# A change to a kernel

A Trainium2 kernel in raw Bass. Each change is traced through the code before it is run; then its result is given, and at the end why.

## The inputs

From the reference program:

~~~python
kernel_name = 'mk_gnn_preln_d4_gnn_r16_a83d61'
~~~

The reference program's inputs, by name, type and shape:

~~~text
x: float32 [3125, 128]
src: int32 [50000]
dst: int32 [50000]
edge_weight: float32 [50000]
L0_gnn_W0: float32 [128, 64]
L0_gnn_b0: float32 [64]
L0_gnn_W1: float32 [128, 64]
L0_gnn_b1: float32 [64]
L0_gnn_fc0: float32 [64, 1]
L0_gnn_bf0: float32 [1]
L0_gnn_fc1: float32 [64, 1]
L0_gnn_bf1: float32 [1]
L1_gnn_W_lin: float32 [128, 128]
L1_gnn_b_lin: float32 [128]
L1_gnn_W_att: float32 [256, 4]
L1_gnn_b_att: float32 [4]
L2_gnn_Wq1: float32 [128, 512]
L2_gnn_bq1: float32 [512]
L2_gnn_Wk1: float32 [128, 512]
L2_gnn_bk1: float32 [512]
L2_gnn_Wv1: float32 [128, 512]
L2_gnn_bv1: float32 [512]
L2_gnn_Ws1: float32 [128, 512]
L2_gnn_bs1: float32 [512]
L2_gnn_Wq2: float32 [512, 256]
L2_gnn_bq2: float32 [256]
L2_gnn_Wk2: float32 [512, 256]
L2_gnn_bk2: float32 [256]
L2_gnn_Wv2: float32 [512, 256]
L2_gnn_bv2: float32 [256]
L2_gnn_Ws2: float32 [512, 128]
L2_gnn_bs2: float32 [128]
L3_gnn_ln_gamma: float32 [128]
L3_gnn_ln_beta: float32 [128]
L3_gnn_W: float32 [128, 256]
L3_gnn_b: float32 [128]
~~~

## The kernel

This version passes the check below. Parts that the changes do not touch are left out, as marked.

~~~python
import concourse.bass as bass
from concourse import mybir
from contextlib import ExitStack
class Steps:
    def __init__(self, eng, sem, i, per, first=0):
        self.eng, self.sem, self.start, self.per, self.n = eng, sem, i * per + first, per, 0
    def did(self, ins):
        self.n += 1
        ins.then_inc(self.sem, 1)
    def link(self, ins):
        self.did(ins)
        self.eng.wait_ge(self.sem, self.start + self.n)
    def end(self):
        assert self.n == self.per, (self.n, self.per)
def gnn_stack(nc, a, out):
# ... lines 16 to 19 left out
    P, F = 128, 128
# ... lines 21 to 24 left out
    NP = NB * P
    J = 400
# ... lines 27 to 32 left out
    U = S4 * HU
# ... lines 34 to 38 left out
    CH = NB // CB
    CN = CB * P
    BIG = float(2.0 ** 120)
    NG = J // HU
    NS = 5
# ... lines 44 to 49 left out
    assert 0 < EP <= P and P * JM + EP * HU == E and CH * CB == NB and NG % NS == 0 and NG % 2 == 0 and G * U >= (E + NB * (P - 1)) // P
    ctx = ExitStack()
    with ctx:
# ... lines 53 to 64 left out
        t_v0 = dram("t_v0", [NP, F])
        t_v1 = dram("t_v1", [NP, 65])
        t_xl = dram("t_xl", [NP, 140])
        t_h2 = dram("t_h2", [NP, F])
        t_kv = dram("t_kv", [NP, 512])
        t_h3 = dram("t_h3", [NP, F])
# ... lines 71 to 73 left out
        acc = sb("acc", [P, NB, 512])
# ... lines 75 to 101 left out
        accf = acc[:, :, :].rearrange("p a b -> p (a b)")
        bigf = big[:, :, :].rearrange("p a b -> p (a b)")
        ring = carve(0, [U, F])
        ring140 = carve(0, [U, 140])
# ... lines 106 to 178 left out
        sc_idx = sb("sc_idx", [P, NS * HU], i32)
        sc_rec = [sb("sc_rec_s", [P, NS * HU, RW[0]]), sb("sc_rec_d", [P, NS * HU, RW[1]])]
# ... lines 181 to 212 left out
        psum_blocks = psf[:, 0:NP].rearrange("p (b f) -> p b f", f=P)
# ... lines 214 to 277 left out
        s_sc = [sem(f"scattered{k}") for k in range(NS)]
        s_cp = sem("scatter_slots_filled")
        s_scd = sem("scatter_order_done")
        s_gate = sem("gate")
        s_rec = sem("rec_back")
# ... lines 283 to 300 left out
        for stage, per in (("n0", NLN), ("n4", 2)):
# ... lines 302 to 306 left out
        def ph(name):
            if name not in made:
                made[name] = sem(name)
            return made[name]
        rounds = {n: r for r, n in enumerate(("L0h1", "L0h2", "L1C", "L2A", "L2D", "L3"))}
        rel_rounds = {n: r for r, n in enumerate(("L1", "L1C", "L2A", "L2D"))}
        EARLIER = {"L0h2": 1, "L3": 2, "L2D": 1}
        SHARED = {"L0h1": "sum", "L0h2": "sum", "L3": "sum", "L2A": "dot", "L2D": "dot"}
        HALVES = G * S4
        RING = {"L0h2": 0, "L1C": HALVES, "L2A": 2 * HALVES, "L2C": 3 * HALVES, "L2D": 4 * HALVES + XH, "L2F": 5 * HALVES + XH}
        CLOSED = {"L0h1": 1, "L0h2": 2, "L1C": 3, "L2F": 4, "L3": 5}
        KEPT = {"L0h1": 1, "L1C": 2, "L2C": 3}
        SCORED = {"L1": 1, "L2A": 2, "L2D": 3}
        BANKS = [range(b, min(b + 4, NB)) for b in range(0, NB, 4)]
        NBK = len(BANKS)
        TURNED = {"n0": 0, "n1": CH + 1, "n2": CH + NBK + 2, "n3": 2 * CH + NBK + 3, "n4": 3 * CH + NBK + 4}
        ROOTS = {"n0": 0, "statistics": CH}
        NORMED = {"n1": 0, "n2": NB, "n3": 2 * NB, "n3b": 3 * NB}
        VARS = {"n1": 0, "n2": 1, "n3": 2, "n3b": 3}
        HT = {"n0": 0, "n1": CH, "n2": CH + NBK, "n3b": 2 * CH + NBK, "n4": 3 * CH + NBK}
        MM = {"n0": 0, "n1": CH + 1, "n3": CH + NBK + 1, "n4": 2 * CH + NBK + 1}
        STORED = {"n0": 0, "n2": CH + 1, "n2b": 2 * CH + 2}
        FILLED = {"n2": 0, "n2b": CH, "n3": 2 * CH}
        ROWS = {"n0": 0, "n2": 16 * CH, "n2b": 32 * CH, "n3": 48 * CH}
        FREE = {"n2": 1, "n2b": 2, "n3": 3}
        ROOTD = float(F) ** -0.5
        SORTED = {"keys_ready": 1, "degrees": 2, "bases": 3, "ends": 4}
        SENT = [NG // NS - (h == NS - 1) for h in range(NS)]
        VALUES = [2 * SENT[g] * HU * 16 + CB * 16 for g in range(NS)]
        assert NS == CH
# ... lines 337 to 347 left out
        def copied(i, h):
            return (2 * (NG // 2) if h < 2 else 2 * G) * 16 + (i + 1) * 16
# ... lines 350 to 384 left out
        def _(sp):
# ... lines 386 to 394 left out
            def key_rows(o):
                sp.wait_ge(ph("keyT_written"), 16 * o + 16)
                with sp.Fori(0, NG // 2) as i:
                    for s in (0, 1):
                        sp.wait_ge(ph("key_rows_used"), o * NG + i * 2 + s + 1)
# ... lines 400 to 417 left out
                   (wk1, a["L2_gnn_Wk1"]), (w3, a["L3_gnn_W"]), (wq1[:, :], a["L2_gnn_Wq1"]), (wv1[:, :], a["L2_gnn_Wv1"]), (ws1[:, :], a["L2_gnn_Ws1"]),
                   (rows3[:, 0, :], a["L3_gnn_ln_gamma"].partition_broadcast(P)),
                   (rows3[:, 1, :], a["L3_gnn_ln_beta"].partition_broadcast(P)),
                   (rows3[:, 2, :], a["L3_gnn_b"].partition_broadcast(P)),
                   (rows3[:, 3, :], a["L1_gnn_b_lin"].partition_broadcast(P))]
            for h in range(4):
                wts.append((wkT[:, h, 128:129], a["L2_gnn_bk1"][h * F:(h + 1) * F].rearrange("(f a) -> f a", a=1)))
                wts.append((bq1T[:, h:h + 1], a["L2_gnn_bq1"][h * F:(h + 1) * F].rearrange("(f a) -> f a", a=1)))
                wts.append((bs1T[:, h:h + 1], a["L2_gnn_bs1"][h * F:(h + 1) * F].rearrange("(f a) -> f a", a=1)))
                for n in (h, 4 + h, 8 + h):
                    wts.append((bv4[n:n + 1, h, :], a["L2_gnn_bv1"][h * F:(h + 1) * F].rearrange("(a f) -> a f", a=1)))
            assert len(wts) == NWT
            for dst_t, w in wts:
                sp.dma_start(dst_t, w).then_inc(s_wt, 16)
            key_rows(0)
            with sp.Fori(0, CH) as i:
                sp.wait_ge(ph("n0_evac"), i + 2)
                sp.dma_start(table_rows(t_v0, i), vs).then_inc(ph("node_rows"), 16)
                sp.wait_ge(ph("node_rows"), ROWS["n0"] + i * 16 + 16)
                sp.sem_inc(ph("node_stored"), 1)
            key_rows_out(1)
            key_rows(1)
            def records_back(o):
                sp.wait_ge(s_scd, o + 1)
                sp.dma_start(rec[o][:, :, :].rearrange("p t w -> p (t w)"),
                             rec_dram[o].rearrange("(p t) w -> p (t w)", p=P)[:, 0:T * RW[o]]).then_inc(s_rec, 16)
            def rel_rows_out(o):
                sp.wait_ge(s_rele, 2 if o == 0 else 3)
                sp.dma_start(relT_dram[o].rearrange("(q r) e -> r q e", q=4), relTs[0:TQ, :, :]).then_inc(s_relw, 16)
                if o == 0:
                    sp.dma_start(dloT_dram.rearrange("(q r) e -> r q e", q=4), dloTs[0:TQ, :, :]).then_inc(s_relw, 16)
            def rel_rows(name, o):
                used = ph("rel_used")
                if name == "L1":
                    sp.sem_inc(used, 2)
                with sp.Fori(0, G) as i:
                    for h in range(S4):
                        sp.wait_ge(used, rel_rounds[name] * G * S4 + half_no(i, h) + 1)
                        rows_h = relT_dram[o][tiles_of(i, h), :].rearrange("t e -> (t e)")
                        sp.dma_start(relB[:, h % 2, :], rows_h.partition_broadcast(P)).then_inc(s_relB[h % 2], 16)
                        if name == "L1":
                            dlo_h = dloT_dram[tiles_of(i, h), :].rearrange("t e -> (t e)")
# ... lines 460 to 466 stand in the diff
            sp.wait_ge(s_relw, 32)
            rel_rows("L1", 0)
            sp.wait_ge(ph("scored"), SCORED["L1"])
            sp.dma_start(pos_dram.rearrange("(r x) f -> r (x f)", x=XR), shown[0:TQ, :, :].rearrange("p x f -> p (x f)")).then_inc(ph("pos_written"), 16)
            records_back(1)
            rel_rows_out(1)
            for g in range(NS):
                sp.wait_ge(s_sc[g], VALUES[g])
                sp.dma_start(table_rows(t_xl, g)[:, :, F:F + 12], node1[:, g * CB:(g + 1) * CB, 0:12]).then_inc(ph("xl_table"), 16)
            sp.wait_ge(s_relw, 48)
            rel_rows("L1C", 1)
            sp.wait_ge(ph("kept"), KEPT["L1C"])
            for i in range(CH):
                sp.wait_ge(ph("node_filled"), FILLED["n2"] + i + 1)
                sp.dma_start(table_rows(t_h2, i), h_all[:, i * CB:(i + 1) * CB, :]).then_inc(ph("node_rows"), 16)
                sp.wait_ge(ph("node_rows"), ROWS["n2"] + i * 16 + 16)
                sp.sem_inc(ph("node_stored"), 1)
            def rel_row_l2a(i, h):
                sp.wait_ge(ph("rel_used"), rel_rounds["L2A"] * G * S4 + half_no(i, h) + 1)
                rows_h = relT_dram[1][tiles_of(i, h), :].rearrange("t e -> (t e)")
                sp.dma_start(relB[:, h % 2, :], rows_h.partition_broadcast(P)).then_inc(s_relB[h % 2], 16)
            def rows_out(i, h):
                sp.wait_ge(s_gath[h], gathered("L2A", i))
                sp.sem_inc(s_gate, 1)
                sp.dma_start(rows_h2[:, ds((i * U + h * HU) * F, HU * F)].rearrange("p (k f) -> p k f", f=F),
                             ring[:, h * HU:(h + 1) * HU, :]).then_inc(s_rows[h], 16)
            def rows_in(i, h):
                sp.wait_ge(ph("ring_free"), RING["L2C"] + half_no(i, h) + 1)
                sp.sem_inc(s_gate, 1)
                sp.dma_start(ring[:, h * HU:(h + 1) * HU, :],
                             rows_h2[:, ds((i * U + h * HU) * F, HU * F)].rearrange("p (k f) -> p k f", f=F)).then_inc(s_rows[h], 16)
            for h in range(S4):
                rel_row_l2a(0, h)
                if h >= 2:
                    rows_out(0, h - 2)
            with sp.Fori(1, G) as i:
                for h in range(S4):
                    rel_row_l2a(i, h)
                    rows_out(*((i, h - 2) if h >= 2 else (i - 1, h + 2)))
            for h in (2, 3):
                rows_out(G - 1, h)
            for h in range(S4):
# ... lines 509 to 511 left out
            sp.wait_ge(ph("scored"), SCORED["L2A"])
# ... lines 513 to 524 left out
            for e in range(XH):
                h = e % S4
                sp.wait_ge(ph("ring_free"), RING["L2C"] + HALVES + e + 1)
                for c in (0, QU):
                    tiles = nc.values_load_multi_w_load_instructions(
                        tile_x[0:1, e * HU + c:e * HU + c + QU], engines=[mybir.EngineType.SP], min_val=0, max_val=T - 1,
                        skip_runtime_bounds_check_because="the table holds tile numbers or zero")[1]
                    for k in range(QU):
                        sp.dma_start(ring[:, h * HU + c + k, :], rows_h2[:, ds(tiles[k] * F, F)]).then_inc(s_rows[h], 16)
            for i in range(CH):
                sp.wait_ge(ph("node_filled"), FILLED["n2b"] + i + 1)
                sp.dma_start(table_rows(t_kv, i), kv[i % 2]).then_inc(ph("node_rows"), 16)
                sp.wait_ge(ph("node_rows"), ROWS["n2b"] + i * 16 + 16)
                sp.sem_inc(ph("node_stored"), 1)
            sp.wait_ge(ph("stage_free"), FREE["n2b"])
            def rel_row_l2d(i, h):
                sp.wait_ge(ph("rel_used"), rel_rounds["L2D"] * G * S4 + half_no(i, h) + 1)
                rows_h = relT_dram[1][tiles_of(i, h), :].rearrange("t e -> (t e)")
                sp.dma_start(relB[:, h % 2, :], rows_h.partition_broadcast(P)).then_inc(s_relB[h % 2], 16)
            def values_out(i, h):
                sp.wait_ge(s_gath[h], gathered("L2D", i))
# ... lines 546 to 570 left out
            for i in range(CH):
                sp.wait_ge(ph("node_filled"), FILLED["n3"] + i + 1)
                sp.dma_start(table_rows(t_h3, i), msg_all[:, i * CB:(i + 1) * CB, :]).then_inc(ph("node_rows"), 16)
# ... lines 574 to 580 left out
        def _(pool):
# ... lines 582 to 587 left out
            nc.gpsimd.iota(padb[:, JM:JE], [[1, HU]], base=T * P - EP * HU, channel_multiplier=HU, allow_small_or_imprecise_dtypes=True).then_inc(s_cst, 1)
            nc.gpsimd.memset(one_column[:, :], 1.0)
            nc.gpsimd.iota(tile_no[:, :], [[1, 4]], base=0, channel_multiplier=4, allow_small_or_imprecise_dtypes=True).then_inc(ph("tile_numbers"), 1)
            nc.gpsimd.memset(ones, 1.0).then_inc(s_cst, 1)
            pool.wait_ge(s_cst, 8)
            nc.gpsimd.affine_select(out=ident[:, :], in_=ident[:, :], compare_op=ALU.not_equal, fill=1.0,
                                    base=0, pattern=[[-1, P]], channel_multiplier=1).then_inc(s_cst, 1)
            nc.gpsimd.affine_select(out=lower, in_=lower, compare_op=ALU.is_gt, fill=0.0,
                                    base=0, pattern=[[1, P]], channel_multiplier=-1).then_inc(s_cst, 1)
            def gate(s, n):
                pool.wait_ge(s, n)
                pool.sem_inc(s_gate, 1)
            def scatter(o):
                def slots(i, h, free):
                    if free:
                        pool.wait_ge(s_sc[h], (o * SENT[h] + i) * HU * 16)
                        pool.sem_inc(s_gate, 1)
                    pool.wait_ge(ph("rows_ready"), o * NG + i * NS + h + 1)
                    pool.sem_inc(s_gate, 1)
                    j = i * NS * HU + h * HU
                    at = slice(h * HU, (h + 1) * HU)
                    nc.gpsimd.tensor_copy(sc_idx[:, at], rowI[o][:, ds(j, HU)]).then_inc(s_cp, 1)
                    nc.gpsimd.tensor_copy(sc_rec[o][:, at, :], recE[o][:, ds(j, HU), :]).then_inc(s_cp, 1)
                def send(h, ks):
                    for k in ks:
                        nc.gpsimd.indirect_dma_start(
                            rec_dram[o], bass.IndirectOffsetOnAxis(ap=sc_idx[:, h * HU + k:h * HU + k + 1], axis=0),
                            sc_rec[o][:, h * HU + k, :], None).then_inc(s_sc[h], 16)
                def group(i, h, nxt, free):
                    gate(s_cp, (o * (NG - 1) + i * NS + h) * 2 + 2)
                    send(h, range(0, QU))
                    if nxt:
                        slots(*nxt, free)
                    send(h, range(QU, HU))
                last = NG // NS - 1
                slots(0, 0, o == 1)
                for h in range(NS):
                    group(0, h, (0, h + 1) if h < NS - 1 else (1, 0), o == 1 or h == NS - 1)
                with pool.Fori(1, last) as i:
                    for h in range(NS):
                        group(i, h, (i, h + 1) if h < NS - 1 else (i + 1, 0), True)
                for h in range(NS - 1):
                    group(last, h, (last, h + 1) if h < NS - 2 else None, True)
# ... lines 631 to 637 stand in the diff
                def slots(i, h, again):
                    if again:
                        pool.wait_ge(s_gath[h], (r * G + i) * HU * 16)
                        pool.sem_inc(s_gate, 1)
                    nc.gpsimd.tensor_copy(idx_slot[:, h * HU:(h + 1) * HU],
                                          rec[o][:, tiles_of(i, h), 0].bitcast(i32)).then_inc(ph("indices"), 1)
                def fetch(h, ks):
                    for k in ks:
                        to = kv_slots(h)[:, k, :] if name == "L2D" else landing[:, h * HU + k, 0:width]
                        nc.gpsimd.indirect_dma_start(
                            to, None, table,
                            bass.IndirectOffsetOnAxis(ap=idx_slot[:, h * HU + k:h * HU + k + 1], axis=0)).then_inc(s_gath[h], 16)
                def half(i, h, nxt, again):
                    gate(ph("indices"), r * G * S4 + half_no(i, h) + 1)
                    if name in RING:
                        gate(ph("ring_free"), RING[name] + half_no(i, h) + 1)
                        if name == "L2A" and not (isinstance(i, int) and i == 0):
                            gate(s_rows[h], copied(i - 1, h))
                        if name == "L2D" and not (isinstance(i, int) and i == 0):
                            gate(s_rows[h], values_copied(i - 1, h))
                        if name == "L2D" and isinstance(i, int) and i == 0 and h >= 2:
                            gate(ph("n2b_evac"), NB + 2 + (h - 1) * HU)
                    elif not (isinstance(i, int) and i == 0):
                        gate(sig(name, "_product"), nth(name, i, h) - S4 + 3)
                    fetch(h, range(0, QU))
                    if nxt:
# ... lines 664 to 669 stand in the diff
                    for h in range(S4):
                        half(i, h, (i, h + 1) if h < S4 - 1 else (i + 1, 0), True)
                for h in range(S4):
                    half(G - 1, h, (G - 1, h + 1) if h < S4 - 1 else None, True)
# ... lines 674 to 694 stand in the diff
            gate(ph("tile_cols_kept"), 1)
            for to, c in ((picks, 0), (passed, 1)):
                for q in range(4):
                    nc.gpsimd.tensor_scalar(to[0:TQ, q, :], extra_no[0:TQ, :], tile_cols[0:TQ, c, q:q + 1], None, ALU.is_ge).then_inc(ph("extra_numbers"), 1)
            gate(ph("extra_numbers"), 9)
            nc.gpsimd.tensor_tensor(picks[0:TQ, :, :], picks[0:TQ, :, :], passed[0:TQ, :, :], ALU.subtract).then_inc(ph("picks_made"), 1)
            gate(ph("sm_carried"), 4)
            gate(ph("extras_known"), 1)
            for at, end in ((0, 1028), (1540, 2052), (2564, 3076)):
                nc.gpsimd.memset(accf[:, at:end], 0.0)
            nc.gpsimd.memset(accf[:, 7172:NB * 512], 0.0).then_inc(ph("L2C_zeroed"), 1)
            for h in range(3):
                gate(ph("sm_returned"), h + 1)
# ... lines 708 to 717 stand in the diff
            flow = Steps(dve, ph("flow"), 0, 0)
            link = flow.link
            def bc(v, n):
                return v.unsqueeze(len(v.shape)).to_broadcast(list(v.shape) + [n])
            link(V.memset(kI, NP))
            link(V.memset(oI, NP))
            link(V.memset(wF, 0.0))
            link(V.memset(fill[0], 0.0))
            link(V.memset(fill[1], 0.0))
            V.memset(bv4[:, :, :], 0.0)
            V.memset(fill[0].rearrange("p (t w) -> p t w", w=RW[0])[:, :, 1], -1.0)
            V.memset(fill[1].rearrange("p (t w) -> p t w", w=RW[1])[:, :, 1], -1.0).then_inc(s_pad, 1)
            V.memset(x[:, NFULL, :], 0.0).then_inc(s_xz, 1)
            link(V.memset(zero_s[:, :], 0.0))
            dve.wait_ge(s_cst, 10)
            link(V.tensor_scalar(flag0, pidx[:, 0:1], float(EP), None, ALU.is_ge))
            link(V.tensor_scalar(padb[:, JM:JE], padb[:, JM:JE], flag0[:, 0:1], None, ALU.mult))
            link(V.memset(padb[:, 0:JM], 0.0))
            link(V.memset(padb[:, JE:J], 0.0))
            dve.sem_inc(ph("key_rows_used"), 2)
            def keys(o):
                key = kI if o == 0 else oI
                link(V.tensor_single_scalar(tI, key, P - 1, ALU.bitwise_and))
                link(V.tensor_copy(loF[o], tI))
                dve.sem_inc(ph("sort_steps"), 1)
                link(V.tensor_single_scalar(tI, key, 7, ALU.arith_shift_right))
                link(V.tensor_copy(hiF[o], tI))
            def records_of_edges(o):
                other = oI if o == 0 else kI
                link(V.tensor_copy(recE[o][:, :, 1], loF[o]))
                link(V.tensor_copy(recE[o][:, :, 0].bitcast(i32), other))
                if o == 0:
                    link(V.tensor_copy(recE[0][:, :, 2], wF))
            def high_one_hots(o, i, s):
                return V.tensor_tensor(ohhi[:, s, :].rearrange("p (k b) -> p k b", b=NB),
                                       bc(hiF[o][:, ds(i * 2 * HU + s * HU, HU)], NB),
                                       bval[:, 0:NB].unsqueeze(1).to_broadcast([P, HU, NB]), ALU.is_equal)
            def count_tiles(o):
                with dve.Fori(0, NG // 2) as i:
                    for s in (0, 1):
                        dve.wait_ge(ph("counted"), o * NG + i * 2 + s + 1)
                        V.tensor_tensor(ohlo[:, s * HU:(s + 1) * HU, :], bc(loF[o][:, ds(i * 2 * HU + s * HU, HU)], P),
# ... lines 760 to 776 left out
                dve.wait_ge(ph("counts_kept"), (o + 1) * NG + 2)
# ... lines 778 to 788 left out
            def rows_of_edges(o):
                def low(i, s):
                    g = o * NG + i * 2 + s
                    dve.wait_ge(s_rowsB[s], (o * (NG // 2) + i + 1) * 16)
                    dve.wait_ge(ph("found"), g + 1)
                    V.tensor_scalar(ohTl[:, s, :], loB[:, s, :], pidx[:, 0:1], None, ALU.is_equal).then_inc(ph("key_rows_used"), 1)
                def high(i, s):
                    g = o * NG + i * 2 + s
# ... lines 797 to 800 left out
                def mask(i, s):
                    g = o * NG + i * 2 + s
# ... lines 803 to 805 left out
                def then(i, s):
                    g = o * NG + i * 2 + s
# ... lines 808 to 821 left out
                    V.scalar_tensor_tensor(rowI[o][:, ds(i * 2 * HU + s * HU, HU)], low_, float(TP), high_, ALU.mult, ALU.add).then_inc(ph("rows_ready"), 1)
                last = NG // 2 - 1
# ... lines 824 to 857 left out
                    m = nth(name, i, h)
                    s = h % 2
                    dve.wait_ge(sig(name, "_product"), m + 1)
                    if weighted:
                        V.tensor_copy(relw[:, s, :, 0:2], rec[o][:, tiles_of(i, h), 1:3]).then_inc(sig(name, "_weights"), 1)
                        dve.wait_ge(sig(name, "_weights"), m + 1)
                        for k in range(HU):
                            last = V.tensor_scalar(oh[:, s * HU + k, :], iota_p, relw[:, s, k, 0:1], relw[:, s, k, 1:2],
                                                   ALU.is_equal, ALU.mult)
                        last.then_inc(sig(name, "_onehot"), 1)
                    else:
                        one_hots(oh[:, s * HU:(s + 1) * HU, :], o, i, h, iota_p).then_inc(sig(name, "_onehot"), 1)
                each_half(dve, half)
            def records(o):
                dve.wait_ge(s_rec, 16 * (o + 1))
                V.tensor_copy(blk[o][:, :], mapI[o]).then_inc(s_relf, 1)
                V.tensor_copy(relF, rec[o][:, :, 1]).then_inc(s_relf, 1)
                dve.wait_ge(s_relf, o * 2 + 2)
                dve.sem_inc(ph("rel_ready"), 1)
            dve.wait_ge(ph("sources_loaded"), 32)
            keys(0)
            count_tiles(0)
            rows_of_edges(0)
            dve.wait_ge(s_x, 32)
            dve.sem_inc(ph("node_turned"), 1)
            with dve.Fori(0, CH) as i:
                s = Steps(dve, ph("node_dve"), i, NLN, DONE["n0"])
                dve.wait_ge(ph("node_turned"), TURNED["n0"] + i + 1)
                layer_norm(s, x[:, ds(i * CB, CB), :], lambda: dve.wait_ge(ph("node_root"), ROOTS["n0"] + i + 1))
                s.link(V.tensor_scalar(hs, hs, 0.0, None, ALU.max))
                s.end()
            keys(1)
            count_tiles(1)
            rows_of_edges(1)
            records(0)
            link(V.tensor_single_scalar(dI, rec[0][:, :, 0].bitcast(i32), P - 1, ALU.bitwise_and))
            link(V.tensor_copy(dloF, dI))
            dve.sem_inc(ph("dlo_ready"), 1)
            link(V.tensor_single_scalar(dI, rec[0][:, :, 0].bitcast(i32), 7, ALU.arith_shift_right))
            link(V.tensor_copy(dhiF, dI))
            dve.wait_ge(ph("node_rows"), ROWS["n0"] + 16 * CH)
            dve.wait_ge(s_rele, 2)
            link(V.tensor_copy(iota_p, iota_f[:, :]))
# ... lines 901 to 908 stand in the diff
                y, q = acc[:, :, 200:264], acc[:, :, 264:328]
                link(V.tensor_scalar(m, dg, 0.0, None, ALU.is_gt))
                link(V.tensor_tensor(t, dg, m, ALU.mult))
                link(V.tensor_scalar(r, m, -1.0, 1.0, ALU.mult, ALU.add))
                link(V.tensor_tensor(t, t, r, ALU.add))
                link(V.reciprocal(r, t))
                link(V.tensor_tensor(r, r, m, ALU.mult))
                link(V.tensor_tensor(y, agg, bc(r, 64), ALU.mult))
                link(V.tensor_tensor(y, y, brow[:, 0:1, hop * 64:hop * 64 + 64].to_broadcast([P, NB, 64]), ALU.add))
                link(V.tensor_tensor(q, y, brow[:, 1:2, hop * 64:hop * 64 + 64].to_broadcast([P, NB, 64]), ALU.mult))
                link(V.tensor_reduce(z, q, AX, ALU.add))
                dve.sem_inc(ph("l0e_sum"), 1)
                dve.wait_ge(ph("l0e_gate"), hop + 1)
                link(V.scalar_tensor_tensor(q, y, 0.0, bc(g, 64), ALU.min, ALU.mult))
                link(V.scalar_tensor_tensor(q, y, 0.0, q, ALU.max, ALU.add))
                xp = x[:, :, hop * 64:hop * 64 + 64]
                link(V.tensor_tensor(xp, xp, q, ALU.add))
            dve.wait_ge(s_w0, 128)
            encode(0, acc[:, :, 0:64], acc[:, :, 128])
            sweep_one_hots("L0h2", 0, True)
            dve.wait_ge(ph("closed"), CLOSED["L0h2"])
            encode(1, psum_blocks[:, :, 0:64], psum_blocks[:, :, 64])
            def statistics(stage, wait=None):
                for b in range(NB):
                    if wait is not None:
                        dve.wait_ge(ph("node_normed"), wait + b + 1)
                    flow.did(V.bn_stats(bst[:, b, :], (x if wait is None else h_all)[:, b, :]))
                dve.wait_ge(ph("flow"), flow.start + flow.n)
                for b in range(NB):
                    flow.did(V.bn_aggr(mean_var[:, b, :], bst[:, b, :]))
                dve.wait_ge(ph("flow"), flow.start + flow.n)
                link(V.tensor_scalar(dev, mean_var[:, :, 1], 1e-5, None, ALU.add))
                dve.sem_inc(ph("node_stats"), 1)
                dve.wait_ge(ph("node_root"), ROOTS["statistics"] + VARS[stage] + 1)
                link(V.reciprocal(inv, dev))
                link(V.scalar_tensor_tensor(shift, mean_var[:, :, 0], -1.0, inv, ALU.mult, ALU.mult))
                dve.sem_inc(ph("node_stats"), 1)
            dve.wait_ge(s_wt, NWT * 16)
            for n in range(3):
                link(V.tensor_reduce(third[:, n:n + 1], ident[0:12, 4 * n:4 * n + 4], AX, ALU.add))
            bv_all, bv_now, bv_out = bv4[:, :, :].rearrange("p h f -> p (h f)"), bv_part[0:12, :], bv12[:, :, :].rearrange("p h f -> p (h f)")
            for n in range(3):
                link(V.tensor_copy(bv_now, bv_all))
# ... lines 952 to 962 left out
            for n, bank in enumerate(BANKS):
                part = slice(bank[0], bank[-1] + 1)
                dve.wait_ge(ph("node_mm"), MM["n1"] + n + 1)
                link(V.tensor_tensor(xl[:, part, :], psum_blocks[:, part, :], rows3[:, 3:4, :].to_broadcast([P, len(bank), F]), ALU.add))
# ... lines 967 to 976 left out
            for table, values in ((node12, node1[:, :, 12:16]), (node11, node1[:, :, 0:4])):
                link(V.tensor_copy(rest, values))
                split(link, [table[:, :, c, :] for c in range(3)], rest)
# ... lines 980 to 1134 left out
            def messages_first(i, h):
                s = h % 2
                dve.wait_ge(ph("L1C_looked"), half_no(i, h) + 1)
                rel_one_hots("L1C", i, h, ohTb[:, s, :]).then_inc(ph("rel_used"), 1)
                dve.wait_ge(ph("L1C_product"), half_no(i, h) + 1)
                one_hots(oh[:, s * HU:(s + 1) * HU, :], 1, i, h).then_inc(ph("L1C_onehot"), 1)
            def messages(i, h):
                s = Steps(dve, ph("L1C_dve"), i, 5 * S4)
                s.n = 5 * h
                pl = looked_up("L1C", i, h)
                dve.wait_ge(s_gath[h], gathered("L1C", i))
                z = zE[:, h % 2, :, :]
                g = ring140[:, h * HU:(h + 1) * HU, :]
# ... lines 1148 to 1156 left out
            dve.wait_ge(ph("xl_table"), 16 + 16 * NS)
# ... lines 1158 to 1161 left out
            dve.wait_ge(ph("closed"), CLOSED["L1C"])
            link(V.tensor_tensor(x[:, :, :], x[:, :, :], psum_blocks, ALU.add))
            dve.sem_inc(ph("kept"), 1)
# ... lines 1165 to 1173 left out
            statistics("n2")
# ... lines 1175 to 1180 left out
            def scores_l2a(i, h, nxt):
# ... lines 1182 to 1184 left out
                def total(k):
                    dve.wait_ge(sig("L2A", "_multiplied"), m * HU + k + 5)
                    V.tensor_reduce(aS[:, s * HU + k, 0:2], prod[:, k % 4, 0:2 * P].rearrange("p (h c) -> p h c", h=2), AX,
                                    ALU.add).then_inc(sig("L2A", "_reduced"), 1)
                dve.wait_ge(s_gath[h], gathered("L2A", i))
                for k in range(HU):
                    dve.wait_ge(sig("L2A", "_q"), m * HU + k + 1)
                    q = ps[:, k % 4, :].rearrange("p (h c) -> p h c", h=4)
                    g = ring[:, h * HU + k, :].unsqueeze(1).to_broadcast([P, 4, F])
                    dve.wait_ge(ph("L2A_summed"), m * HU + k + 1)
                    dve.wait_ge(sig("L2A", "_reduced"), m * HU + k + 1)
                    V.tensor_tensor(prod[:, k % 4, :].rearrange("p (h c) -> p h c", h=4), q, g, ALU.mult).then_inc(sig("L2A", "_multiplied"), 1)
# ... lines 1197 to 1202 left out
                pl = looked_up("L2A", i, h)
                dve.wait_ge(ph("L2A_summed"), m * HU + HU + 4)
                dve.wait_ge(sig("L2A", "_reduced"), m * HU + HU + 4)
                V.tensor_tensor(alpha[:, tiles_of(i, h), :], aS[:, sl, :], pl, ALU.add).then_inc(sig("L2A", "_scored"), 1)
            def one_hots_l2a(i, h):
                s = h % 2
                dve.wait_ge(sig("L2A", "_looked"), half_no(i, h) + 1)
                rel_one_hots("L2A", i, h, ohTq[:, s, :])
                rel_one_hots("L2A", i, h, ohT[:, s, :]).then_inc(ph("rel_used"), 1)
# ... lines 1212 to 1218 left out
            dve.wait_ge(ph("node_stored"), STORED["n2"] + CH + 1)
# ... lines 1220 to 1223 left out
            dve.wait_ge(sig("L2A", "_scored"), G * S4 + 2)
# ... lines 1225 to 1239 left out
            def values_l2c(now, nxt):
                m, s, _, _, table, first = now
                windows = [w for c in (0, QU) for w in nc.values_load_multi_w_load_instructions(
                    table[0:1, ds(first + c, QU)], engines=[mybir.EngineType.DVE], min_val=0, max_val=(NB - 1) * 4 * PER + PER - 1,
# ... lines 1244 to 1270 left out
            dve.sem_inc(ph("kept"), 1)
# ... lines 1272 to 1274 left out
            for i in range(CH):
                for b in range(CB):
                    n = i * CB + b
                    dve.wait_ge(ph("n2b_mm"), n + 1)
                    if b == 0 and i >= 2:
                        dve.wait_ge(ph("node_stored"), STORED["n2b"] + i)
# ... lines 1281 to 1285 left out
            dve.wait_ge(ph("node_stored"), STORED["n2b"] + CH)
# ... lines 1287 to 1292 left out
            def one_hots_l2d(i, h):
                dve.wait_ge(sig("L2D", "_looked"), nth("L2D", i, h) + 1)
                rel_one_hots("L2D", i, h, ohT[:, h % 2, :]).then_inc(ph("rel_used"), 1)
            def scores_l2d(i, h, nxt):
                s = h % 2
                m = nth("L2D", i, h)
                sl = slice(s * HU, (s + 1) * HU)
                def total(k):
                    dve.wait_ge(sig("L2D", "_multiplied"), m * HU + k + 5)
                    V.tensor_reduce(aS[:, s * HU + k, 0:2], ps[:, k % 4, 0:2 * P].rearrange("p (h c) -> p h c", h=2), AX,
                                    ALU.add).then_inc(sig("L2D", "_reduced"), 1)
                dve.wait_ge(s_gath[h], gathered("L2D", i))
                for k in range(HU):
                    dve.wait_ge(sig("L2D", "_q"), m * HU + k + 1)
                    q = ps[:, k % 4, 0:2 * P]
                    V.tensor_tensor(q, q, kv_slots(h)[:, k, 0:256], ALU.mult).then_inc(sig("L2D", "_multiplied"), 1)
# ... lines 1309 to 1314 left out
                dve.wait_ge(sig("L2D", "_reduced"), m * HU + HU + 4)
                V.tensor_copy(alpha[:, tiles_of(i, h), 0:2], aS[:, sl, 0:2]).then_inc(sig("L2D", "_scored"), 1)
# ... lines 1317 to 1328 left out
            dve.wait_ge(sig("L2D", "_scored"), 2 * G * S4 + 2)
# ... lines 1330 to 1352 left out
            link(V.tensor_tensor(x[:, :, :], x[:, :, :], psum_blocks, ALU.add))
            dve.sem_inc(ph("node_turned"), 1)
            dve.sem_inc(ph("node_stored"), 1)
            statistics("n3")
            statistics("n3b", NORMED["n3"])
# ... lines 1358 to 1366 left out
            for i in range(CH):
                part = slice(i * CB, (i + 1) * CB)
                dve.wait_ge(ph("node_mm"), MM["n3"] + i + 1)
# ... lines 1370 to 1376 left out
            sweep_one_hots("L3", 1, False)
            dve.wait_ge(ph("closed"), CLOSED["L3"])
            dve.sem_inc(ph("node_turned"), 1)
            for i in range(CH):
                part = slice(i * CB, (i + 1) * CB)
                V.tensor_tensor(acc[:, part, 0:F], psum_blocks[:, part, :], bc(sums[:, part, 3], F), ALU.mult).then_inc(ph("node_dve"), 1)
# ... lines 1383 to 1388 left out
        def _(act):
            A = nc.scalar
            act.sem_inc(ph("counts_kept"), 2)
            def keep_counts(o):
                act.wait_ge(ph("keyT_turned"), o + 1)
                A.activation(loTs[0:JQ, :, :].rearrange("p q e -> p (q e)"), ps[0:JQ, 7, :], ACT.Copy).then_inc(ph("keyT_copied"), 1)
                with act.Fori(0, NG // 2) as i:
                    for s in (0, 1):
                        act.wait_ge(ph("counted"), o * NG + i * 2 + s + 3)
                        A.activation(counts[:, :, ds(i * 2 * HU + s * HU, HU)],
                                     ps[:, 4 + s, 0:HU * NB].rearrange("p (k b) -> p b k", b=NB), ACT.Copy).then_inc(ph("counts_kept"), 1)
            def high_bases(o):
                act.wait_ge(ph("sort_steps"), SORTED["bases"] + o * 4)
                with act.Fori(0, NG // 2) as i:
                    for s in (0, 1):
                        act.wait_ge(ph("found"), o * NG + i * 2 + s + 1)
# ... lines 1405 to 1410 left out
            with act.Fori(0, CH) as i:
                act.wait_ge(ph("node_dve"), DONE["n0"] + i * NLN + VAR)
                A.activation(st[:, 32:32 + CB], st[:, 24:24 + CB], ACT.Sqrt).then_inc(ph("node_root"), 1)
                act.wait_ge(ph("node_turned"), TURNED["n0"] + i + 2)
                act.wait_ge(ph("node_mm"), MM["n0"] + i + 1)
                A.activation(hT, psf[:, 0:CN], ACT.Copy).then_inc(ph("node_hT"), 1)
                act.wait_ge(ph("node_mm"), MM["n0"] + i + 2)
                act.wait_ge(ph("node_stored"), STORED["n0"] + i + 1)
# ... lines 1419 to 1491 left out
            def keep_h2(i):
                act.wait_ge(ph("node_normed"), NORMED["n2"] + (i + 1) * CB)
                act.sem_inc(ph("node_filled"), 1)
                act.wait_ge(ph("node_turned"), TURNED["n2"] + i + 2)
                A.activation(h2T[:, i * CN:(i + 1) * CN], psf[:, 0:CN], ACT.Copy).then_inc(ph("node_hT"), 1)
            root("n2")
            norm("n2", 0, h_all, ACT.Relu, x)
            for i in range(CH):
                if i + 1 < CH:
                    norm("n2", i + 1, h_all, ACT.Relu, x)
                keep_h2(i)
            def sum_heads(i, h):
                s = h % 2
                m = half_no(i, h)
                act.wait_ge(sig("L2A", "_scored"), m + 1)
                for k in range(HU):
                    act.wait_ge(sig("L2A", "_multiplied"), m * HU + k + 5)
# ... lines 1509 to 1513 left out
            act.sem_inc(sig("L2A", "_scored"), 2)
# ... lines 1515 to 1519 left out
            act.wait_ge(ph("kept"), KEPT["L2C"])
            keep_flags(0)
            for i in range(CH):
                for h in range(4):
                    act.wait_ge(ph("n2b_o"), i * 4 + h + 1)
                    at = 2048 - 1024 * (h % 2)
                    A.activation(acc[:, i * CB:(i + 1) * CB, h * P:(h + 1) * P], psf[:, at:at + CN].rearrange("p (b f) -> p b f", f=P),
# ... lines 1527 to 1543 left out
            root("n3")
            for i in range(CH):
                norm("n3", i, h_all, ACT.Relu, x)
# ... lines 1547 to 1549 left out
            for i in range(CH):
                act.wait_ge(ph("node_turned"), TURNED["n3"] + i + 2)
# ... lines 1552 to 1556 left out
        def _(pe):
            M = nc.tensor
            def count(o):
# ... lines 1560 to 1564 left out
                with pe.Fori(0, NG // 2) as i:
                    for s in (0, 1):
                        pe.wait_ge(ph("tile_keys"), o * NG + i * 2 + s + 1)
                        pe.wait_ge(ph("counts_kept"), o * NG + i * 2 + s + 1)
# ... lines 1569 to 1578 left out
            def find(o):
                def compare(i, s):
                    g = o * NG + i * 2 + s
# ... lines 1582 to 1588 left out
                def add_up(i, s):
                    g = o * NG + i * 2 + s
# ... lines 1591 to 1600 left out
                end = NG // 2 - 1
# ... lines 1602 to 1617 left out
            def sweep_sums(name, o, width, degrees=False):
# ... lines 1619 to 1621 left out
                def half(i, h):
# ... lines 1623 to 1625 left out
                    for k in range(HU):
# ... lines 1627 to 1630 left out
                        ins = M.matmul(psum_blocks[:, ds(b, 1), 0:width], oh[:, s, :], ring[:, h * HU + k, 0:width].unsqueeze(1),
# ... lines 1632 to 1647 left out
            with pe.Fori(0, CH) as i:
                pe.wait_ge(ph("node_dve"), DONE["n0"] + i * NLN + NLN)
# ... lines 1650 to 1652 left out
                pe.wait_ge(ph("node_hT"), HT["n0"] + i + 1)
# ... lines 1654 to 1672 left out
            sweep_sums("L0h1", 0, F, True)
            pe.wait_ge(ph("kept"), KEPT["L0h1"])
            sweep_sums("L0h2", 0, 65)
# ... lines 1676 to 1704 left out
            for bank in BANKS:
                pe.wait_ge(ph("node_normed"), NORMED["n1"] + bank[-1] + 1)
                for b in bank:
                    last = M.transpose(psum_blocks[:, b, :], h_all[:, b, :], ident[:, :])
                last.then_inc(ph("node_turned"), 1)
            for n, bank in enumerate(BANKS):
                pe.wait_ge(ph("node_hT"), HT["n1"] + n + 1)
                for b in bank:
                    nodes = hT_all[:, b * P:(b + 1) * P]
                    M.matmul(ps[:, 7, b * 8:(b + 1) * 8], nodes, watt[:, :], start=True, stop=True)
                    last = M.matmul(psum_blocks[:, b, :], nodes, wlin[:, :], start=True, stop=True)
# ... lines 1716 to 1783 left out
            def look_up(name, i, h, blocks, one_hots):
                pe.wait_ge(ph("rel_used"), rel_rounds[name] * G * S4 + half_no(i, h) + 3)
                pe.wait_ge(ph(name + "_read"), half_no(i, h) + 1)
                table = node12[:, :, :, :].rearrange("p b c f -> p b (c f)")
                for k in range(HU):
                    last = M.matmul(ps[:, 7, k * 12:(k + 1) * 12].unsqueeze(1), one_hots[:, h % 2, k * P:(k + 1) * P],
                                    table[:, ds(blocks[k], 1), :], start=True, stop=True)
# ... lines 1791 to 1797 left out
            for what in ("_product", "_looked"):
                pe.sem_inc(ph("L1C" + what), 2)
            pe.sem_inc(ph("L1C_read"), 1)
            open_sums(7, True)
            def look_c(i, h):
                look_up("L1C", i, h, blocks_of(1, i, h), ohTb)
            def sums_c(i, h):
# ... lines 1805 to 1808 left out
                for k in range(HU):
                    last = M.matmul(psum_blocks[:, ds(blocks[k], 1), :], oh[:, (h % 2) * HU + k, :],
                                    ring140[:, h * HU + k, 0:F].unsqueeze(1), start=False, stop=False)
# ... lines 1812 to 1816 left out
            pe.wait_ge(ph("kept"), KEPT["L1C"])
# ... lines 1818 to 1824 left out
            turn_h("n2", 0, h_all)
            for i in range(CH):
                pe.wait_ge(ph("node_hT"), HT["n2"] + i + 1)
                if i + 1 < CH:
                    turn_h("n2", i + 1, h_all)
# ... lines 1830 to 1835 left out
            pe.wait_ge(ph("stage_free"), FREE["n2"])
            pe.sem_inc(ph("L2A_read"), 1)
            pe.sem_inc(sig("L2A", "_looked"), 2)
            pe.sem_inc(ph("L2A_summed"), 4)
            pe.sem_inc(sig("L2A", "_multiplied"), 4)
            pe.sem_inc(sig("L2A", "_reduced"), 4)
            def queries_l2a(i, h):
# ... lines 1843 to 1845 left out
                pe.wait_ge(ph("rel_used"), rel_rounds["L2A"] * G * S4 + m + 3)
                for k in range(HU):
                    pe.wait_ge(sig("L2A", "_multiplied"), m * HU + k + 1)
                    M.matmul(ps[:, k % 4, :].unsqueeze(1), ohT[:, s, k * P:(k + 1) * P], big[:, ds(blocks[k], 1), :],
                             start=True, stop=True).then_inc(sig("L2A", "_q"), 1)
                look_up("L2A", i, h, blocks, ohTq)
# ... lines 1852 to 1855 left out
            def values_l2c(m, h, loaded):
                pe.wait_ge(s_rows[h], loaded)
                pe.wait_ge(ph("L2C_onehot"), m + 1)
                for k in range(HU):
                    if k % QU == 0:
                        pe.wait_ge(ph("L2C_added"), m * HU + k + QU)
                    M.matmul(ps[:, k, 0:4 * WN], ring[:, h * HU + k, :], ohw[:, h % 2, k * P:(k + 1) * P],
# ... lines 1863 to 1870 left out
            def by_heads(n, to, weights):
                for h in range(4):
                    last = M.matmul(to, acc[:, n, h * P:(h + 1) * P], weights(h), start=h == 0, stop=h == 3)
                return last
            pe.wait_ge(ph("n2b_ready"), 1)
            pe.wait_ge(ph("kept"), KEPT["L2C"])
# ... lines 1877 to 1879 left out
            for i in range(CH):
                pe.wait_ge(ph("n2b_flT"), i + 1)
                for h in range(4):
                    if h > 1:
                        pe.wait_ge(ph("n2b_h1"), i * 4 + h - 1)
                    by_nodes(2048 - 1024 * (h % 2),
                             [(wv1[:, h * P:(h + 1) * P],
                               lambda c, w: acc[:, i * CB + c // P:i * CB + (c + w) // P, h * P:(h + 1) * P]),
# ... lines 1888 to 1901 left out
            def queries_l2d(i, h):
                s = h % 2
                m = nth("L2D", i, h)
                blocks = blocks_of(1, i, h)
                pe.wait_ge(ph("rel_used"), rel_rounds["L2D"] * G * S4 + half_no(i, h) + 3)
                for k in range(HU):
                    pe.wait_ge(sig("L2D", "_reduced"), m * HU + k + 1)
                    last = M.matmul(ps[:, k % 4, 0:256].unsqueeze(1), ohT[:, s, k * P:(k + 1) * P], q2[:, ds(blocks[k], 1), :],
                                    start=True, stop=True)
                    last.then_inc(sig("L2D", "_q"), 1)
                pe.wait_ge(sig("L2D", "_q"), m * HU + HU)
                pe.sem_inc(sig("L2D", "_looked"), 1)
# ... lines 1914 to 1924 left out
            def sums_f(i, h):
# ... lines 1926 to 1929 left out
                for k in range(HU):
                    last = M.matmul(psum_blocks[:, ds(blocks[k], 1), :], ohv[:, (h % 2) * HU + k, :],
# ... lines 1932 to 1945 left out
            sweep_sums("L3", 1, F)
            def turn_sums(i):
# ... lines 1948 to 1950 left out
                for b in range(CB):
                    at = 2048 * (i % 2) + b * P
                    last = M.transpose(psf[:, at:at + P], acc[:, i * CB + b, 0:F], ident[:, :])
# ... lines 1954 to 1983 left out
~~~

## The check

Each version is built for the chip and then run in the instruction-level simulator with its race detector on. The run must end, and the outputs must be finite and agree with the reference within bounds. A version can fail by a data race, a semaphore race, a deadlock, NaN or inf, wrong values, a read of memory that it has not written, or a refusal by the build. The simulator fills memory that was never written with NaN and refuses most reads of bytes that still belong to an earlier tile.

## Change 1, to the kernel above

~~~diff
--- before.py
+++ after.py
@@ -460,7 +460,7 @@
                             sp.dma_start(dloB[:, h % 2, :], dlo_h.partition_broadcast(P)).then_inc(s_dloB[h % 2], 16)
             records_back(0)
             rel_rows_out(0)
-            sp.wait_ge(ph("kept"), KEPT["L0h1"])
+            sp.wait_ge(ph("v1_ready"), 1)
             sp.dma_start(t_v1.rearrange("(b p) f -> p b f", p=P), acc[:, :, 64:129]).then_inc(ph("v1_table"), 16)
             sp.wait_ge(ph("n1_done"), 1)
             sp.dma_start(t_xl.rearrange("(b p) f -> p b f", p=P)[:, :, 0:F], xl).then_inc(ph("xl_table"), 16)
@@ -631,7 +631,7 @@
                 for h in range(NS):
                     gate(s_sc[h], (o + 1) * SENT[h] * HU * 16)
                 pool.sem_inc(s_scd, 1)
-            def gathers(name, o, table, width, landing):
+            def gathers(name, o, table, width, landing, *ready):
                 r = rounds[name]
                 if name in RING and RING[name] == 0:
                     pool.sem_inc(ph("ring_free"), S4)
@@ -664,6 +664,8 @@
                         slots(*nxt, again)
                     fetch(h, range(QU, HU))
                 slots(0, 0, r > 0)
+                for stored, n in ready:
+                    gate(stored, n)
                 for h in range(S4):
                     half(0, h, (0, h + 1) if h < S4 - 1 else (1, 0), r > 0 or h == S4 - 1)
                 with pool.Fori(1, G - 1) as i:
@@ -674,21 +676,16 @@
             gate(s_filled, 32)
             scatter(0)
             gate(s_rec, 16)
-            gate(ph("node_rows"), ROWS["n0"] + 16 * CH)
-            gate(ph("rows_ready"), 2 * NG)
-            gathers("L0h1", 0, t_v0, 128, ring)
-            gate(ph("v1_table"), 16)
-            gathers("L0h2", 0, t_v1, 65, ring)
+            gathers("L0h1", 0, t_v0, 128, ring, (ph("node_rows"), ROWS["n0"] + 16 * CH), (ph("rows_ready"), 2 * NG))
+            gathers("L0h2", 0, t_v1, 65, ring, (ph("v1_table"), 16))
             scatter(1)
             gate(ph("pos_written"), 16)
             for b in range(NB):
                 nc.gpsimd.indirect_dma_start(
                     node1[:, b, 4:12], None, pos_dram,
                     bass.IndirectOffsetOnAxis(ap=node_pos[:, b:b + 1], axis=0)).then_inc(s_sc[b // CB], 16)
-            gate(ph("xl_table"), 16 + 16 * NS)
-            gathers("L1C", 1, t_xl, 140, ring140)
-            gate(ph("node_rows"), ROWS["n2"] + 16 * CH)
-            gathers("L2A", 1, t_h2, F, ring)
+            gathers("L1C", 1, t_xl, 140, ring140, (ph("xl_table"), 16 + 16 * NS))
+            gathers("L2A", 1, t_h2, F, ring, (ph("node_rows"), ROWS["n2"] + 16 * CH))
             gate(ph("sm_turned"), 5)
             nc.gpsimd.iota(extra_no, [[1, NX]], base=0, channel_multiplier=0, allow_small_or_imprecise_dtypes=True).then_inc(ph("extra_numbers"), 1)
             gate(ph("extra_numbers"), 1)
@@ -708,10 +705,8 @@
                 nc.gpsimd.memset(tot[:, h, :], 0.0)
                 nc.gpsimd.memset(pw[:, h, :], 0.0).then_inc(ph("L2C_zeroed"), 1)
             gate(ph("sm_back"), 4)
-            gate(ph("node_rows"), ROWS["n2b"] + 16 * CH)
-            gathers("L2D", 1, t_kv, 512, None)
-            gate(ph("node_rows"), ROWS["n3"] + 16 * CH)
-            gathers("L3", 1, t_h3, F, ring)
+            gathers("L2D", 1, t_kv, 512, None, (ph("node_rows"), ROWS["n2b"] + 16 * CH))
+            gathers("L3", 1, t_h3, F, ring, (ph("node_rows"), ROWS["n3"] + 16 * CH))
         @block.vector
         def _(dve):
             V = nc.vector
@@ -901,8 +896,10 @@
             V.memset(zero_b, 0.0).then_inc(ph("sums_zero"), 1)
             sweep_one_hots("L0h1", 0, True)
             dve.wait_ge(ph("closed"), CLOSED["L0h1"])
-            link(V.tensor_copy(acc[:, :, 0:F], psum_blocks))
+            link(V.tensor_copy(acc[:, :, 64:F], psum_blocks[:, :, 64:F]))
             link(V.tensor_copy(acc[:, :, 128], weights_sum))
+            dve.sem_inc(ph("v1_ready"), 1)
+            link(V.tensor_copy(acc[:, :, 0:64], psum_blocks[:, :, 0:64]))
             dve.sem_inc(ph("kept"), 1)
             def encode(hop, agg, dg):
                 m, t, r, z, g = (l0_small[:, n, 0:NB] for n in range(5))
~~~

### Trace

1. Hunks in order.
 - SP: the wait before the `t_v1` store changes from `kept` ≥ 1 to a new semaphore `v1_ready` ≥ 1. The store reads `acc[:, :, 64:129]`.
 - Pool, `gathers`: gains `*ready`, a list of (semaphore, count) pairs.
 - Pool, `gathers` body: the pairs are gated after `slots(0, 0, r > 0)` and before the first `half`. `slots` writes `idx_slot[:, 0:HU]` from `rec[o]`.
 - Pool, call sites for L0h1, L0h2, L1C and L2A: the gates on `node_rows`, `rows_ready`, `v1_table` and `xl_table` become `ready` arguments.
 - Pool, L2D and L3: the same for `node_rows`.
 - DVE: one copy of `acc[:, :, 0:F]` is split into columns 64:128, then column 128, then `v1_ready`, then columns 0:64, then `kept`.

2. The DVE split. Does the store read bytes that are not yet written? It reads columns 64 to 128 inclusive, which is 65 columns. `link(V.tensor_copy(acc[:, :, 64:F], ...))` supplies 64 to 127 and `link(V.tensor_copy(acc[:, :, 128], weights_sum))` supplies 128. Each `link` waits on `flow` for its own completion, so `dve.sem_inc(ph("v1_ready"), 1)` comes after both landed. The later copy writes columns 0 to 63, disjoint from the DMA source. `encode(0, ...)` puts y and q in 200:264 and 264:328, also disjoint. The column arithmetic closes this.

3. Is the PSUM still protected? PE waits `kept` ≥ 1 before `sweep_sums("L0h2", ...)`. The increment of `kept` follows the linked copy of 0:64, so all 128 columns of `psum_blocks` are read first. DVE may read PSUM and write fp32 to SBUF, so the sliced operands are legal. `kept` is still raised once here, and `KEPT` keeps its values. `v1_ready` has one increment and one waiter. The extra `flow` step is counted by the same `Steps` object, so the targets stay consistent.

4. Pool, L0h1 (r = 0, o = 0). `slots(0, 0, False)` copies `rec[0][:, tiles_of(0, 0), 0]` before `node_rows` and `rows_ready` are checked. Who writes `rec[0]`? The DMA in `records_back(0)`, whose increment brings `s_rec` to 16; `gate(s_rec, 16)` remains before the call. The table reads and the writes to `ring` happen in `fetch`, after the `ready` loop. The allocation of `idx_slot` is left out, so whether it shares bytes with sort scratch cannot be decided here.

5. Pool, L0h2 (r = 1, o = 0). `slots(0, 0, True)` waits `s_gath[0]` ≥ G * HU * 16, which is all of L0h1's slot 0 gathers. They have therefore finished reading `idx_slot[:, 0:HU]`. `rec[0]` has been in place since `s_rec` 16. `t_v1` is read only after `v1_table` ≥ 16, in the `ready` loop. This one is ordered.

6. Pool, L1C (r = 2, o = 1). The first `slots` now reads `rec[1]`, a different buffer. Which wait covers its load? Before the change Pool ran `gate(ph("xl_table"), 16 + 16 * NS)` first. The covering chain was as follows.
 - SP runs `records_back(1)`: it waits `s_scd` ≥ 2 and issues the DMA into `rec[1]`, raising `s_rec` to 32.
 - DVE's `records(1)` waits `s_rec` ≥ 32 before reading `rec[1]`, and its results lead to the relative rows.
 - SP's `rel_rows_out(1)` waits `s_rele` ≥ 3.
 - Only after that does SP issue the NS final `xl_table` stores.
 Some lines between `rel_ready` and `s_rele` are left out, but the SP order shows that the final `xl_table` values can only come after the issue of the `rec[1]` load and this `s_rele` wait.

7. The new Pool sequence is `scatter(1)`, `gate(ph("pos_written"), 16)`, NB indirect DMAs into `node1`, and then `slots(0, 0, True)`. Among its waits and signals, by value:
 - `s_sc[h]` ≥ 2 * SENT[h] * HU * 16: the scatters into `rec_dram[1]` landed. This says nothing about the load back.
 - `s_scd` becomes 2; this is a signal from Pool to SP, with no answer returned to Pool.
 - `pos_written` ≥ 16: SP issues this store before `records_back(1)` in program order, so it cannot certify the later DMA.
 - `s_gath[0]` ≥ 2 * G * HU * 16: finished L0h1 and L0h2 gathers, both of which precede `scatter(1)`.
 The only explicit Pool wait on `s_rec` is for 16, the load of `rec[0]`. The value 32 is not waited for.

8. Could the many indirect DMAs between `pos_written` and the copy supply an order? They carry `s_sc[b // CB]` increments, but Pool does not wait for those before `slots`. Their issue takes time and may let the load of `rec[1]` land first, but duration is not an order. The Trainium skill, under "DMA: Bandwidth & Descriptors", says that an issuing engine must wait for the full completion semaphore of a DMA before it issues a dependent DMA, and that nothing orders DMAs across the 16 engines. The copy is a Pool engine instruction reading SBUF beside an SP DMA writing it, so the same need holds.

9. Does the later gate help? `gate(stored, n)` with `xl_table` runs after `slots(0, 0, r > 0)` has issued the copy. It orders `fetch` and the subsequent `slots(0, 1)`, but not the first copy of `rec[1][:, tiles_of(0, 0), 0]`. The bytes overlap: SP's DMA writes `rec[1]` tiles 0:T over every record column, and column 0 of the first group is among them. The suspicion follows through to an unordered write and read.

10. The remaining calls. L2A (r = 3), L2D and L3 also read `rec[1]`, but Pool has by then passed the `xl_table` gate inside L1C, so the chain of step 6 is behind them. Their first `slots` reuses slot 0 only after `s_gath[0]` ≥ r * G * HU * 16. Tables and landings are touched after the `ready` gates. In L2A, the wait on `node_rows` still precedes any read of `t_h2`. No cycle appears, because the only wait that now stands ahead of a moved gate, the one on `s_gath[0]` in `slots`, is met by gathers of earlier rounds, which Pool has already issued.

11. Weighing. The early L1C index copy and the `rec[1]` load have no semaphore path between them on any schedule. On actual timing the load probably lands before the copy, since NB indirect DMAs are issued in between, so stale indices or unwritten bytes are less likely than a detector report. The DVE/SP half of the change is sound. The forecast is a data race on `rec[1]` in SBUF between SP's load and Pool's first `slots` of L1C.

Verdict before the run: it fails with a data race (chance of passing: 5 in 100).

### Result

The version failed with a data race.

~~~text
RaceCondition: Single-core race (core 0)
READ(rec_d) without proper synchronization with prior op WRITE(rec_d) that updates rec_back to 32, but this READ only waited on rec_back >= 16. The prior op is SDMA packets on HWDGE queue of SP (qSPDynamicHW) engines 0,1,2,3,4,5,6,7,8,9,10,11,12,13,14,15 (#273 on engine 0).
Prior Instruction I-264 :  SP DMACopy wait:S[scatter_order_done]>=2 out=[dt.float32@rec_d_set:[[832, 128], [1, 832]]] in=[dt.float32@rec_by_dst_set:[[852, 128], [1, 832]]] queue=qSPDynamicHW mode=Copy oob_is_err=True cce_op=AluOpType.bypass single_packet=False ant_dge_precooked=True  update:S[rec_back]+=16
Current Instruction I-3513 :  PL TensorCopy out=[dt.int32@idx_slot_set:[[32, 128], [1, 8]]] in=[dt.int32@rec_d_set:[[832, 128], [2, 8]]]  update:S[indices]++1
~~~

## Trying a fix

Steps 6, 7 and 9 found this fault: SP's load I-264 into `rec_d` raises `rec_back` to 32, while Pool's `TensorCopy` I-3513, the first `slots` of L1C, has waited only for 16. The repair tried here supplies `gate(s_rec, 32)` ahead of that copy; a `ready` pair would come after it.

~~~diff
--- before.py
+++ after.py
@@ -685,4 +685,5 @@
                     node1[:, b, 4:12], None, pos_dram,
                     bass.IndirectOffsetOnAxis(ap=node_pos[:, b:b + 1], axis=0)).then_inc(s_sc[b // CB], 16)
+            gate(s_rec, 32)
             gathers("L1C", 1, t_xl, 140, ring140, (ph("xl_table"), 16 + 16 * NS))
             gathers("L2A", 1, t_h2, F, ring, (ph("node_rows"), ROWS["n2"] + 16 * CH))
~~~

The count 32 is the full completion of both record loads, so the first copy reads landed bytes, and L2A, L2D and L3 inherit the order. No deadlock appears: `records_back(1)` needs only `s_scd` at 2, which Pool raises at the end of `scatter(1)`, before the new gate. The remaining risk is a second fault behind the stopped run, such as a left-out use of `idx_slot` bytes before L2A or L2D. That risk is modest. Chance of passing: 87 in 100.

The patched version passed the check.

The pass confirms that `gate(s_rec, 32)` cures the race in the simulator; the patched version was not run on a chip. The forecast's "needs only `s_scd` at 2" is too narrow: SP must first pass `sp.wait_ge(ph("scored"), SCORED["L1"])` and issue the `pos_written` store, which Pool has already awaited. The index copy gives up its overlap with the record load, but still precedes the `xl_table` gate. No other printed call needs mending.

## Why change 1 failed

The deciding rule is on the Trainium skill's DMA page: a DMA's data is known to have landed only at the full completion count. Before the change, `gate(ph("xl_table"), 16 + 16 * NS)` stood ahead of the L1C index copy and covered the load indirectly, through SP's wait in `rel_rows_out(1)`; part of that path is left out. On a chip nothing else orders the two, so the copy could take stale indices; that harm was not run.

The trace in hindsight. Steps 6, 7 and 9 decided it, and they hold. Step 6 rests partly on left-out lines between `rel_ready` and `s_rele`. Step 4 leaves the `idx_slot` allocation open; the patched version's pass shows no conflict there in the simulator. Step 11's view that the load probably lands first is a timing guess that no run tested. No second fault showed.

To carry over. When a gate is moved past a read, such as the first index copy of a gather, check every buffer that the read touches, not only the table the gate names. If the buffer is loaded by a DMA, find before the read a wait for that load's full count, or a wait for a count that can only come after another engine has waited for it.
